# A change to a kernel

A Trainium2 kernel in raw Bass. Each change is traced through the code before it is run; then its result is given, and at the end why.

## The inputs

From the reference program:

~~~python
kernel_name = 'mk_seq_preln_d1_jaxref_r4_7e21e1'
~~~

The reference program's inputs, by name, type and shape:

~~~text
L0_attn_x: float32 [8, 512, 256]
L0_attn_Wq: float32 [256, 256]
L0_attn_Wk: float32 [256, 256]
L0_attn_Wv: float32 [256, 256]
L0_attn_Wo: float32 [256, 256]
L0_attn_norm_w: float32 [256]
L0_ffn_gate_w: float32 [256, 8]
L0_ffn_dense_1_w: float32 [8, 1024, 256]
L0_ffn_dense_1_b: float32 [8, 1024]
L0_ffn_dense_2_w: float32 [8, 256, 512]
L0_ffn_dense_2_b: float32 [8, 256]
~~~

## The kernel

This version passes the check below. Parts that the changes do not touch are left out, as marked.

~~~python
import math
from contextlib import ExitStack
import concourse.bass as bass
from concourse import mybir
ALU = mybir.AluOpType
ACT = mybir.ActivationFunctionType
AX = mybir.AxisListType.X
F32 = mybir.dt.float32
F16 = mybir.dt.float16
I32 = mybir.dt.int32
P = 128
NSEQ, L, D = 8, 512, 256
T = NSEQ * L
C = L // P
KD = D // P
NH = KD
HALF = P // 2
E, FF = 8, 512
FJ = FF // P
RT = 256
SR = RT // P
REGION = T + RT
SPARE = E * REGION
NT = 2 * T // RT + E - 1
ROW = 2 * D + 8
WORDS = ROW // 2
SX = 2.0 ** 11
SW = 2.0 ** 8
SH = 2.0 ** 8
ALPHA, LIMIT = 1.702, 9.0
SILU_MAX = ALPHA * LIMIT / (1 + math.exp(-ALPHA * LIMIT))
EPS_LN, EPS_RMS = 1e-5, 1e-6
WCH = 1024
W1COLS, W2COLS = E * KD * 2 * FF, E * FJ * D
NCH = (W1COLS + W2COLS) // WCH
CPS = NCH // NSEQ
SETUP, ROUTE_A, ROUTE_B, PLAN, WSTEPS = 12, 13, 10, 18, 4
CF = {}
# ... lines 39 to 43 left out
CFN = _at
class Seq:
    def __init__(self, j, c, unroll=2):
        self.j, self.c = j, c
        self.n = unroll * j + c
        self.par = c % 2
        self.half = unroll // 2 * j + c // 2
    def upto(self, per, count=None):
        return self.n * per + (per if count is None else count)
    def upto_half(self, per):
        return self.half * per + per
class Tile(Seq):
    def __init__(self, j, c):
        super().__init__(j, c, 4)
        self.slot = c % 4
        self.turn = j + c // 4
def build_kernel(nc, x, wqkv, wo, norm_w, gate_w, we, b1, b2, cf, ch, pad, out):
    rows_dram = nc.dram_tensor("dispatched_rows", (SPARE + REGION, WORDS), I32).ap()
    with ExitStack() as ctx:
        def sb(name, shape, dt=F32):
            return ctx.enter_context(nc.sbuf_tensor(name, shape, dt))
        def sem(name):
            return ctx.enter_context(nc.semaphore(name))
# ... lines 67 to 83 left out
        qq = sb("qq", [P, NH, L])
        resets = sb("resets", [P, NH * L])
# ... lines 86 to 92 left out
        xn2 = sb("xn2", [P, C, D])
        x2T = sb("x2T", [P, KD, L])
        rows = sb("rows", [P, 2, C, ROW], F16)
        st = sb("st", [P, C, 6])
        st2 = sb("st2", [P, C, 6])
        mv1 = sb("mv1", [P, C, 2])
        mv2 = sb("mv2", [P, C, 2])
        pw = sb("pw", [P, 4, C])
        rs1 = sb("rs1", [P, C])
# ... lines 102 to 123 left out
        ps = ctx.enter_context(nc.psum_tensor("ps", [P, 8, 512], F32))
        def bank(i):
            return ps[:, i, :]
        def bank16(i):
            return ps[:, i, :].bitcast(F16)
        def const(name):
            a, b = CF[name]
            return cfs[:, a:b]
# ... lines 132 to 141 left out
        S = {n: sem(n) for n in names}
        x_in, disp, st_in = ([S[f"{n}{i}"] for i in range(2)] for n in ("x_in", "disp", "st_in"))
        xg_in = [S[f"xg_in{i}"] for i in range(4)]
        rows32 = rows[:].bitcast(F32)
        rows_i = rows[:].bitcast(I32)
        wq_stage = qt[:].rearrange("p a h l -> p (a h l)")[:, 0:3 * KD * D]
        def flat(t):
            names = " ".join("abcde"[:len(t.shape) - 1])
            return t[:].rearrange(f"p {names} -> p ({names})") if len(t.shape) > 2 else t[:]
        def row_buffer(t, i):
            return t[:, i.slot // 2, i.slot % 2 * SR:(i.slot % 2 + 1) * SR]
        def xTm(i):
            return flat(xT)[:, i.par * 4 * RT:(i.par + 1) * 4 * RT].rearrange("p (q t) -> p q t", t=RT)
        def silu_of(i):
            return flat((kk, qq)[i.par]).rearrange("p (q t) -> p q t", t=RT)
        def value_of(i):
            return flat((ff, at)[i.par]).rearrange("p (q t) -> p q t", t=RT)
        def hhl(i):
            return flat((ots, xn2)[i.par]).bitcast(F16).rearrange("p (a q t) -> p a q t", a=2, t=RT)
        def y_of(i):
            return flat(x2T)[:, i.par * SR * D:(i.par + 1) * SR * D].rearrange("p (s d) -> p s d", d=D)
        block = ctx.enter_context(nc.Block())
        x_v = x.rearrange("(s p) d -> p s d", p=P)
        out_v = out.rearrange("(s p) d -> p s d", p=P)
        def wait(eng, name, value):
            if isinstance(value, int) and value <= 0:
                return
            eng.wait_ge(S[name] if isinstance(name, str) else name, value)
        def wait_apart(eng, *waits):
            for name, v in waits:
                wait(eng, name, v)
                if not isinstance(v, int):
                    eng.sem_inc(S["held"], 1)
        def pipelined(eng, first, last, one, unroll=2):
            assert (last - first + 1) % unroll == 0
            with eng.Fori(0, (last - first + 1) // unroll) as j:
                for u in range(unroll):
                    one(j, first + u)
        def stages(c):
            return [0 <= q < NSEQ for q in (c + 2, c + 1, c, c - 1)]
        def iterations(eng, one, first=-2):
            for c in range(first, 1):
                one(0, c)
            pipelined(eng, 1, 4, one)
            for c in range(5, NSEQ + 1):
                one(0, c)
        @block.sync
        def _(sp):
            sp.dma_start(cfs[:], cf).then_inc(S["const_in"], 16)
            sp.dma_start(xs[:, 0], x_v[:, 0:C]).then_inc(x_in[0], 16)
            sp.dma_start(chs[:], ch).then_inc(S["const_in"], 16)
            sp.dma_start(qt[:].rearrange("p a h l -> p (a h l)")[:, 0:3 * KD * D], wqkv).then_inc(S["wq_in"], 16)
            sp.dma_start(xs[:, 1], x_v[:, C:2 * C]).then_inc(x_in[1], 16)
            sp.dma_start(wos[:], wo).then_inc(S["wo_in"], 16)
# ... lines 196 to 204 left out
            sp.wait_ge(S["setup"], 1)
            sp.dma_start(out_v[:, T // P:T // P + SR, :], resets[:, 0:SR * D].rearrange("p (s d) -> p s d", d=D)).then_inc(S["zero_out"], 16)
            def weights_in(m, slot):
                wait_apart(sp, ("we_low", m - 1))
                sp.dma_start(wst[:, slot], we[:, bass.ds(m * WCH, WCH)]).then_inc(st_in[slot], 16)
            weights_in(0, 0)
            weights_in(1, 1)
            def one(j, c):
                b = Seq(j, c)
                def weights(q):
                    if 0 <= c and c * CPS + q + 2 < NCH:
                        weights_in(b.n * CPS + 2 + q, (CPS * c + q) % 2)
                weights(0)
                if c + 3 < NSEQ:
                    a = Seq(j, c + 3)
                    wait_apart(sp, ("xl_ready", b.upto(1, 2)),
                                   ("ss_done", b.upto(1)))
                    sp.dma_start(xs[:, a.par], x_v[:, bass.ds(a.n * C, C)]).then_inc(x_in[a.par], 16)
                if 0 <= c:
                    wait_apart(sp, ("x2_ready", b.upto(C)))
                    sp.dma_start(out_v[:, bass.ds(b.n * C, C)], xr[:]).then_inc(S["x2_out"], 16)
                weights(1)
                weights(2)
                if 0 <= c < NSEQ - 1:
                    wait_apart(sp, ("x2_out", b.upto(16)), ("xn2_ready", b.upto(C)))
                    a = Seq(j, c + 1)
                    sp.dma_start(xr[:], x_v[:, bass.ds(a.n * C, C)]).then_inc(S["xr_in"], 16)
# ... lines 232 to 242 left out
            for i in range(2):
                sp.wait_ge(disp[i], 16 * 2 * C * NSEQ // 2)
            def tile_in(j, c):
                i = Tile(j, c)
                wait_apart(sp, ("tx_done", i.upto(1, -3)),
                               ("meta_ready", i.upto(2, -6)))
                row = sp.value_load(roff[0:1, bass.ds(i.n, 1)], min_val=0, max_val=SPARE)
                sp.dma_start(row_buffer(rows_i, i), rows_dram[bass.ds(row, RT), :].rearrange("(s p) n -> p s n", p=P)).then_inc(xg_in[i.slot], 16)
            for c in range(7):
                tile_in(0, c)
            pipelined(sp, 7, NT - 1, tile_in, 4)
            sp.wait_ge(S["x2_out"], 16 * NSEQ)
            sp.wait_ge(S["zero_out"], 16)
            sp.wait_ge(S["added"], 32 * NT)
        @block.tensor
        def _(pe):
            def chunk(c):
                return slice(c * P, (c + 1) * P)
            def transposed_x(b, part):
                wait(pe, "xT_ready", b.upto(2, 0))
                wait(pe, "x2_ready", b.upto(C, -C))
                wait(pe, ("xh_ready", "xl_ready")[part], b.upto(1))
                for k in range(KD):
                    for c in range(C):
                        mm = pe.transpose(bank16(part)[:, k * L + c * P:k * L + (c + 1) * P],
                                          xhl[:, part, c, k * P:(k + 1) * P], identh)
                mm.then_inc(S["t1_done"], 1)
            def three(o, lhs, rhs):
                terms = [(k, a, c) for k in range(KD) for a, c in ((0, 0), (0, 1), (1, 0))]
                for n, (k, a, c) in enumerate(terms):
                    mm = pe.matmul(o, lhs(a, k), rhs(c, k), start=n == 0, stop=n == len(terms) - 1)
                return mm
            def project_heads(b, which, name):
                for h in range(NH):
                    if which == 1:
                        wait(pe, "v_ready", b.upto(2, h - 1))
                        if h == 0:
                            wait(pe, "xT_ready", b.upto(2))
                    else:
                        wait(pe, "sig_k", b.upto(2 * NH, 2 * h + 2))
                    three(bank(2 + h), lambda a, k: wp[:, a, which, k, h * P:(h + 1) * P],
                          lambda a, k: xT[:, a, k, :]).then_inc(S[name], 1)
            def project_v(b):
                for pair in range(2):
                    wait(pe, "q_done", b.upto(NH, pair + 1))
                    for c in range(2 * pair, 2 * pair + 2):
                        mm = three(bank(2 + pair)[:, c % 2 * D:(c % 2 + 1) * D],
                                   lambda a, k: xT[:, a, k, chunk(c)], lambda a, k: wp[:, a, 2, k, :])
                    mm.then_inc(S["vp_done"], 1)
            def scores(b):
                wait(pe, "qt_ready", b.upto(1))
                wait(pe, "ssv_ready", b.upto(1, 0))
                wait(pe, "route_b", b.upto(ROUTE_B, 2 - 2 * ROUTE_B))
                for h in range(NH):
                    wait(pe, "kt_ready", b.upto(NH, h + 1))
                    for c in range(C):
                        mm = pe.matmul(bank(4 + h)[:, chunk(c)], kk[:, h, chunk(c)], qt[:, b.par, h, chunk(c)],
                                       start=True, stop=True)
                    mm.then_inc(S["a_done"], 1)
            def keys(b):
                for h in range(NH):
                    wait(pe, "sq_ready", b.upto(NH, h + 1 - NH))
                    for c in range(C - 1):
                        mm = pe.transpose(bank(6 + h)[:, chunk(c)], kk[:, h, chunk(c)], ident)
                    mm.then_inc(S["kt_done"], 1)
            def states(b):
                wait(pe, "at_ready", b.upto(2 * NH))
                wait(pe, "kts_ready", b.upto(NH))
                wait(pe, "v_ready", b.upto(2))
                for h in range(NH):
                    for c in range(C - 1):
                        mm = pe.matmul(bank(4 + h)[:, chunk(c)], kTs[:, h, c, :], vv[:, b.par, c, h * P:(h + 1) * P],
                                       start=True, stop=True)
                mm.then_inc(S["kv_done"], 1)
            def outputs(b):
                wait(pe, "sm_ready", b.upto(5))
                for h in range(NH):
                    for c in range(C):
                        mm = pe.matmul(bank(6 + h)[:, chunk(c)], vv[:, b.par, c, h * P:(h + 1) * P], at[:, h, c, :],
                                       start=True, stop=c == 0)
                        if c:
                            mm = pe.matmul(bank(6 + h)[:, chunk(c)], sm[:, c - 1, h, :], qt[:, b.par, h, chunk(c)],
                                           start=False, stop=True)
                    mm.then_inc(S["ot_done"], 1)
            def squares(b):
                wait(pe, "sq_ready", b.upto(NH))
                for c in range(C):
                    for h in range(NH):
                        mm = pe.matmul(bank(4)[:, c:c + 1], xs[:, 1 - b.par].rearrange("p c d -> p (c d)")[:, h * L + c * P:h * L + (c + 1) * P],
                                       const("ones")[:, 0:1], start=h == 0, stop=h == NH - 1)
                mm.then_inc(S["ss_done"], 1)
            def mixed(b, last):
                if not last:
                    wait(pe, "xT_ready", b.upto(2, 4))
                wait(pe, "x2T_ready", b.upto(KD, 0))
                for c in range(C):
                    for h in range(NH):
                        mm = pe.matmul(bank(c // 2)[:, c % 2 * D:(c % 2 + 1) * D], ots[:, h, chunk(c)], wos[:, h, :],
                                       start=h == 0, stop=h == NH - 1)
                    if c % 2:
                        mm.then_inc(S["y_done"], 1)
            def transposed_x2(b, last):
                wait(pe, "xn2_ready", b.upto(C))
                if not last:
                    wait(pe, "xT_ready", b.upto(2, 6))
                for k in range(KD):
                    for c in range(C):
                        mm = pe.transpose(bank(k)[:, chunk(c)], xn2[:, c, k * P:(k + 1) * P], ident)
                    mm.then_inc(S["x2t_done"], 1)
            def gates(b, last=False):
                wait(pe, "x2T_ready", b.upto(KD))
                if not last:
                    wait(pe, "sm_ready", b.upto(5, 10))
                for c in range(C):
                    for k in range(KD):
                        mm = pe.matmul(bank(5)[:, c * E:(c + 1) * E], x2T[:, k, chunk(c)], gws[:, k, :],
                                       start=k == 0, stop=k == KD - 1)
                mm.then_inc(S["lg_done"], 1)
            def ranks(b):
                wait(pe, "route_a", b.upto(ROUTE_A))
                for c in range(C):
                    for d in range(c + 1):
                        mm = pe.matmul(bank(5)[:, 64 + c * E:64 + (c + 1) * E], upper if d == c else ones16, msel[:, d, :],
                                       start=d == 0, stop=d == c)
                for d in range(C):
                    mm = pe.matmul(bank(5)[:, 128:128 + E], ones16, msel[:, d, :], start=d == 0, stop=d == C - 1)
                mm.then_inc(S["rk_done"], 1)
            def one(j, c):
                n, p, m, r = stages(c)
                a1, a, b, z = (Seq(j, c + 2 - q) for q in range(4))
                if r:
                    transposed_x2(z, last=not p)
                if p:
                    project_heads(a, 1, "kp_done")
                if r:
                    gates(z, last=not m)
                if m:
                    outputs(b)
                if r:
                    ranks(z)
                if p:
                    project_heads(a, 0, "qp_done")
                if m:
                    squares(b)
                    mixed(b, last=not p)
                if p:
                    project_v(a)
                if p:
                    scores(a)
                    keys(a)
                if n:
                    transposed_x(a1, 0)
                    transposed_x(a1, 1)
                if p:
                    states(a)
            pe.wait_ge(S["const_in"], 32)
            pe.wait_ge(S["small_in"], 64)
            pe.wait_ge(S["split_low"], 1)
            one(0, -2)
            one(0, -1)
            pe.wait_ge(S["setup"], SETUP)
            iterations(pe, one, 0)
            def tile_transposed(i):
                wait(pe, xg_in[i.slot], i.turn * 16 + 16)
                wait(pe, "xtc_ready", i.upto(1, -1))
                for part in range(2):
                    for k in range(KD):
                        for s in range(SR):
                            mm = pe.transpose(bank16(4 + i.par)[:, (2 * part + k) * RT + s * P:(2 * part + k) * RT + (s + 1) * P],
                                              row_buffer(rows, i)[:, s, part * D + k * P:part * D + (k + 1) * P], identh)
                mm.then_inc(S["tx_done"], 1)
            def up(i, e):
                pe.wait_ge(S["xtc_ready"], i.upto(1))
                for j in range(FJ):
                    wait(pe, "sv_ready", i.upto(2 * FJ, 2 * j + 2 - 2 * FJ))
                    for g in range(2):
                        terms = [(k, a, c) for k in range(KD) for a, c in ((0, 0), (0, 1), (1, 0))]
                        for n, (k, a, c) in enumerate(terms):
                            lhs = wes[:, a, bass.ds(e * (KD * 2 * FF) + (k * 2 * FF + g * FF + j * P), P)]
                            mm = pe.matmul(bank(j)[:, g * RT:(g + 1) * RT], lhs, xTm(i)[:, 2 * c + k, :],
                                           start=n == 0, stop=n == len(terms) - 1)
                    mm.then_inc(S["g1_done"], 1)
            def down(i, e):
                pe.wait_ge(S["h_ready"], i.upto(4))
                wait(pe, "y_ready", i.upto(SR, -SR))
                for s in range(SR):
                    o = bank(6 + i.par)[:, s * D:(s + 1) * D]
                    pe.matmul(o, ones2[0:2, :], b2s[0:2, bass.ds(e * D, D)], start=True, stop=False)
                    for j in range(FJ):
                        for a, c in ((0, 0), (1, 0), (0, 1)):
                            rhs = wes[:, c, bass.ds(e * (FJ * D) + (W1COLS + j * D), D)]
                            mm = pe.matmul(o, hhl(i)[:, a, j, s * P:(s + 1) * P], rhs, start=False, stop=j == FJ - 1 and (a, c) == (0, 1))
                mm.then_inc(S["g2_done"], 1)
            def tile(j, c, t=True, u=True, d=True):
                i = Tile(j, c)
                if t:
                    tile_transposed(Tile(j, c + 1))
                if u:
                    up(i, pe.value_load(etab[0:1, bass.ds(i.n, 1)], min_val=0, max_val=E - 1))
                if d:
                    z = Tile(j, c - 1)
                    down(z, pe.value_load(etab[0:1, bass.ds(z.n, 1)], min_val=0, max_val=E - 1))
# ... lines 445 to 453 left out
        def _(act):
            act.wait_ge(S["wq_in"], 16)
            act.activation(wq_stage, wq_stage, ACT.Copy, scale=SW).then_inc(S["split_high"], 1)
            act.wait_ge(S["split_high"], 1)
            act.activation(wp[:, 0].rearrange("p q k d -> p (q k d)"), wq_stage, ACT.Copy).then_inc(S["split_high"], 1)
            def split_weights(b, q, slot):
                m = b.n * CPS + q
                act.wait_ge(st_in[slot], (CPS * b.j + (CPS * b.c + q) // 2) * 16 + 16)
                act.activation(wst[:, slot], wst[:, slot], ACT.Copy, scale=SW).then_inc(S["we_scaled"], 1)
                act.wait_ge(S["we_scaled"], m + 1)
                act.activation(wes[:, 0, bass.ds(m * WCH, WCH)], wst[:, slot], ACT.Copy).then_inc(S["we_high"], 1)
            def high(a):
                wait(act, "xn_ready", a.upto(C))
                wait(act, "t1_done", a.upto(2, -1))
                act.activation(xhl[:, 0], xs[:, a.par], ACT.Copy).then_inc(S["xh_ready"], 1)
            def transposed(a, part):
                wait(act, "t1_done", a.upto(2, part + 1))
                wait(act, "vp_done", a.upto(2, 0))
                act.activation(xT[:, part], bank16(part).rearrange("p (k t) -> p k t", t=L), ACT.Copy)\
                    .then_inc(S["xT_ready"], 1)
            def one(j, c):
                n, p, m, r = stages(c)
                a1, a, b, z = (Seq(j, c + 2 - q) for q in range(4))
                slot = lambda q: (CPS * c + q) % 2
                if r:
                    for k in range(KD):
                        act.wait_ge(S["x2t_done"], z.upto(KD, k + 1))
                        wait(act, "lg_done", z.upto(1, 0))
                        act.activation(x2T[:, k], bank(k), ACT.Copy).then_inc(S["x2T_ready"], 1)
                    wait(act, disp[z.par], z.half * (2 * C * 16))
                    act.activation(rows[:, z.par, :, 0:D], xn2[:], ACT.Copy).then_inc(S["rowhi_ready"], 1)
                if p:
                    for h in range(NH):
                        act.wait_ge(S["kp_done"], a.upto(NH, h + 1))
                        if h == 0:
                            wait(act, "kt_ready", a.upto(NH, 0))
                        act.activation(ff[:, h * L:(h + 1) * L], bank(2 + h), ACT.Sigmoid, scale=1 / (SX * SW)).then_inc(S["sig_k"], 1)
                        wait(act, "kt_done", a.upto(NH, 0))
                        act.activation(kk[:, h], bank(2 + h), ACT.Sigmoid, scale=-1 / (SX * SW)).then_inc(S["sig_k"], 1)
                    act.wait_ge(S["sig_k"], a.upto(2 * NH))
                    act.activation(ff[:], ff[:], ACT.Sigmoid).then_inc(S["dec_ready"], 1)
                if m:
                    split_weights(b, 0, slot(0))
                    sq = xs[:, 1 - b.par].rearrange("p c d -> p (c d)")
                    for h in range(NH):
                        act.wait_ge(S["ot_done"], b.upto(NH, h + 1))
                        wait(act, "y_done", b.upto(2, 0))
                        act.activation(ots[:, h], bank(6 + h), ACT.Copy).then_inc(S["ots_ready"], 1)
                        act.activation(sq[:, h * L:(h + 1) * L], bank(6 + h), ACT.Square).then_inc(S["sq_ready"], 1)
                if r:
                    act.wait_ge(S["route_a"], z.upto(ROUTE_A))
                    for i, sign in enumerate((1, -1)):
                        act.activation(wsig[:, i], rc[:, 6], ACT.Sigmoid, scale=sign / SX).then_inc(S["wsig_ready"], 1)
                if p:
                    for h in range(NH):
                        act.wait_ge(S["qp_done"], a.upto(NH, h + 1))
                        wait(act, "qt_ready", a.upto(1, 0))
                        act.activation(qq[:, h], bank(2 + h), ACT.Sigmoid, scale=1 / (SX * SW)).then_inc(S["sig_q"], 1)
                if m:
                    for q in range(1, CPS):
                        split_weights(b, q, slot(q))
                if p:
                    for pair in range(2):
                        act.wait_ge(S["vp_done"], a.upto(2, pair + 1))
                        act.activation(vv[:, a.par, 2 * pair:2 * pair + 2].rearrange("p c d -> p (c d)"), bank(2 + pair), ACT.Copy,
                                       scale=1 / (SX * SW)).then_inc(S["v_ready"], 1)
                if n:
                    wait(act, "xn_ready", a1.upto(C))
                    wait(act, "t1_done", a1.upto(2, -1))
                    act.activation(xhl[:, 0], xs[:, a1.par], ACT.Copy).then_inc(S["xh_ready"], 1)
                if p:
                    for h in range(NH):
                        wait(act, "kt_done", a.upto(NH, h + 1))
                        act.activation(kTs[:, h], bank(6 + h)[:, 0:(C - 1) * P].rearrange("p (c t) -> p c t", t=P),
                                       ACT.Copy).then_inc(S["kts_ready"], 1)
                if n:
                    transposed(a1, 0)
                    transposed(a1, 1)
            for c in range(-2, 3):
                one(0, c)
            pipelined(act, 3, 4, one)
            for c in range(5, NSEQ + 1):
                one(0, c)
            act.wait_ge(S["setup"], SETUP)
            def tile(j, c, t=True, u=True):
                i = Tile(j, c)
                if t:
                    a = Tile(j, c + 1)
                    act.wait_ge(S["tx_done"], a.upto(1))
                    wait(act, "g1_done", a.upto(FJ, -FJ))
                    act.activation(xTm(a), bank16(4 + a.par).rearrange("p (q t) -> p q t", t=RT), ACT.Copy).then_inc(S["xtc_ready"], 1)
                if u:
                    e = act.value_load(etab[0:1, bass.ds(i.n, 1)], min_val=0, max_val=E - 1)
                    wait(act, "h_ready", i.upto(4, -4))
                    for q in range(FJ):
                        act.wait_ge(S["g1_done"], i.upto(FJ, q + 1))
                        act.activation(silu_of(i)[:, q, :], bank(q)[:, 0:RT], ACT.Silu, bias=b1s[:, bass.ds(e * 2 * FJ + q, 1)],
                                       scale=ALPHA / (SX * SW)).then_inc(S["sv_ready"], 1)
                        act.activation(value_of(i)[:, q, :], bank(q)[:, RT:2 * RT], ACT.Identity,
                                       bias=b1s[:, bass.ds(e * 2 * FJ + (FJ + q), 1)],
                                       scale=SH / (ALPHA * SX * SW)).then_inc(S["sv_ready"], 1)
            tile(0, -1, u=False)
            tile(0, 0)
# ... lines 557 to 562 left out
        def _(dve):
            def row_stats(b, src, st_, mv_, stats_sem, mv_sem):
                for c in range(C):
                    dve.bn_stats(st_[:, c, :], src[:, c, :]).then_inc(S[stats_sem], 1)
                wait_apart(dve, (S[stats_sem], b.upto(C)))
                for c in range(C):
                    dve.bn_aggr(mv_[:, c, :], st_[:, c, :]).then_inc(S[mv_sem], 1)
            def stats1(a):
                dve.wait_ge(x_in[a.par], a.upto_half(16))
                row_stats(a, xs[:, a.par], st, mv1, "ln1_stats", "ln1_mv")
            def normalise1(a):
                dve.wait_ge(S["rstd1"], a.upto(1))
                for c in range(C):
                    dve.tensor_scalar(xs[:, a.par, c], xs[:, a.par, c], mv1[:, c, 0:1], rs1[:, c:c + 1], ALU.subtract, ALU.mult)\
                        .then_inc(S["xn_ready"], 1)
            def decays(a):
                d = ff[:].rearrange("p (g s t) -> p g s t", s=2, t=HALF)
                starts = ff[:].rearrange("p (g t) -> p g t", t=HALF)[:, :, 0]
                dve.wait_ge(S["dec_ready"], a.upto(1))
                dve.tensor_copy(resets[:].rearrange("p (g t) -> p g t", t=HALF)[:, :, 0], starts).then_inc(S["scan_prep"], 1)
                dve.wait_ge(S["scan_prep"], a.upto(2, 1))
                dve.memset(starts, 0.0).then_inc(S["scan_prep"], 1)
                dve.wait_ge(S["scan_prep"], a.upto(2))
                dve.tensor_tensor_scan(ff[:], ff[:], resets[:], 0.0, ALU.mult, ALU.add).then_inc(S["scan_done"], 1)
                dve.wait_ge(S["scan_done"], a.upto(1))
                dve.tensor_copy(dmid[:], d[:, :, 0, HALF - 1]).then_inc(S["mid_done"], 1)
                dve.tensor_copy(dend[:], d[:, :, 1, HALF - 1]).then_inc(S["mid_done"], 1)
                dve.wait_ge(S["mid_done"], a.upto(3, 2))
                dve.reciprocal(rmid[:], dmid[:]).then_inc(S["rmid_done"], 1)
                dv, mv = dend[:].rearrange("p (h c) -> p h c", c=C), dmid[:].rearrange("p (h c) -> p h c", c=C)
                dve.tensor_tensor(gg[:], dv[:, :, 0:C - 1], mv[:, :, 1:C], ALU.mult).then_inc(S["mid_done"], 1)
                dve.wait_ge(S["rmid_done"], a.upto(1))
                dve.tensor_tensor(d[:, :, 0, :], d[:, :, 0, :], rmid[:].unsqueeze(2).broadcast_to((P, NH * C, HALF)), ALU.mult)\
                    .then_inc(S["e_done"], 1)
            def keys_queries(a):
                for h in range(NH):
                    dve.wait_ge(S["sig_q"], a.upto(NH, h + 1))
                    dve.scalar_tensor_tensor(out=qq[:, h], in0=bank(2 + h), scalar=1 / (SX * SW), in1=qq[:, h],
                                             op0=ALU.mult, op1=ALU.mult).then_inc(S["q_done"], 1)
                dve.wait_ge(S["q_done"], a.upto(NH))
                dve.wait_ge(S["e_done"], a.upto(1))
                dve.tensor_tensor(flat(qt)[:, a.par * NH * L:(a.par + 1) * NH * L], flat(qq), ff[:], ALU.mult).then_inc(S["qt_ready"], 1)
                dve.wait_ge(S["qt_ready"], a.upto(1))
                for h in range(NH):
                    f = ff[:, h * L:(h + 1) * L]
                    dve.reciprocal(f, f).then_inc(S["re_done"], 1)
            def masks(b):
                wait(dve, "ot_done", b.upto(NH, 0))
                m = const("mask")
                for h in range(NH):
                    dve.wait_ge(S["a_done"], b.upto(NH, h + 1))
                    sc = bank(4 + h).rearrange("p (c t) -> p c t", t=P)
                    dve.tensor_tensor(at[0:HALF, h], sc[0:HALF], m[0:HALF].unsqueeze(1).broadcast_to((HALF, C, P)), ALU.mult)\
                        .then_inc(S["at_ready"], 1)
                    dve.tensor_tensor(at[HALF:P, h, :, HALF:P], sc[HALF:P, :, HALF:P],
                                      m[HALF:P, HALF:P].unsqueeze(1).broadcast_to((HALF, C, HALF)), ALU.mult).then_inc(S["at_ready"], 1)
            def states(b):
                dve.wait_ge(S["kv_done"], b.upto(1))
                kv = ps[:, 4:4 + NH, :]
                g = lambda c: gg[:, :, c:c + 1].broadcast_to((P, NH, P))
                dve.tensor_tensor(sm[:, 0], kv[:, :, 0:P], g(0), ALU.mult).then_inc(S["sm_ready"], 1)
                for c in (1, 2):
                    dve.wait_ge(S["sm_ready"], b.upto(5, 2 * c - 1))
                    dve.tensor_tensor(smt[:], kv[:, :, c * P:(c + 1) * P], sm[:, c - 1], ALU.add).then_inc(S["sm_ready"], 1)
                    dve.wait_ge(S["sm_ready"], b.upto(5, 2 * c))
                    dve.tensor_tensor(sm[:, c], smt[:], g(c), ALU.mult).then_inc(S["sm_ready"], 1)
            def over_experts(v):
                return v.unsqueeze(2).broadcast_to((P, C, E))
            def over_tokens(v):
                return v.unsqueeze(1).broadcast_to((P, C, E))
            def chain(name, z, per):
                k = [0]
                def step(ins, hold=True):
                    ins.then_inc(S[name], 1)
                    k[0] += 1
                    if hold:
                        dve.wait_ge(S[name], z.upto(per, k[0]) if z else k[0])
                    return k[0]
                return step, k
            def route_a(z):
                dve.wait_ge(S["lg_done"], z.upto(1))
                step, k = chain("route_a", z, ROUTE_A)
                logits = bank(5)[:, 0:C * E].rearrange("p (c e) -> p c e", e=E)
                for n, src in ((0, logits), (1, rt[:, 2])):
                    step(dve.tensor_reduce(rc[:, 2 * n], src, AX, ALU.max))
                    step(dve.tensor_tensor(rt[:, 0], src, over_experts(rc[:, 2 * n]), ALU.is_equal))
                    step(dve.tensor_tensor(rt[:, 0], rt[:, 0], over_tokens(const("tie")), ALU.mult))
                    step(dve.tensor_reduce(rc[:, 2 * n + 1], rt[:, 0], AX, ALU.max))
                    step(dve.tensor_tensor(rt[:, 1 + 2 * n], rt[:, 0], over_experts(rc[:, 2 * n + 1]), ALU.is_equal))
                    if n == 0:
                        step(dve.scalar_tensor_tensor(out=rt[:, 2], in0=rt[:, 1], scalar=-3e38, in1=logits, op0=ALU.mult, op1=ALU.add))
                step(dve.tensor_tensor(rc[:, 6], rc[:, 0], rc[:, 2], ALU.subtract), hold=False)
                step(dve.tensor_tensor(msel[:], rt[:, 1], rt[:, 3], ALU.add), hold=False)
                assert k[0] == ROUTE_A
            def route_b(z):
                dve.wait_ge(S["rowhi_ready"], z.upto(1))
                dve.wait_ge(S["rk_done"], z.upto(1))
                step, k = chain("route_b", z, ROUTE_B)
                rank = bank(5)[:, 64:64 + C * E].rearrange("p (c e) -> p c e", e=E)
                step(dve.tensor_tensor(rt[:, 4], rank, over_tokens(cnt[:]), ALU.add))
                step(dve.tensor_tensor(cnt[:], cnt[:], bank(5)[:, 128:128 + E], ALU.add))
                for n in range(2):
                    step(dve.tensor_tensor(rt[:, 5], rt[:, 4], rt[:, 1 + 2 * n], ALU.mult))
                    step(dve.tensor_reduce(rc[:, 4 + n], rt[:, 5], AX, ALU.add))
                step(dve.tensor_copy(dest[:, z.par], rc[:, 4:6]), hold=False)
                dve.wait_ge(S["wsig_ready"], z.upto(2))
                words = rows32[:, z.par]
                step(dve.tensor_scalar(words[:, :, D + 3], rc[:, 1], -1.0, float(E), ALU.mult, ALU.add), hold=False)
                step(dve.tensor_scalar(words[:, :, D + 1], wsig[:, 1], 1 / (SH * SW), None, ALU.mult))
                step(dve.scalar_tensor_tensor(out=words[:, :, D + 2], in0=wsig[:, 0], scalar=1 / (SH * SW), in1=words[:, :, D + 1],
                                              op0=ALU.mult, op1=ALU.subtract), hold=False)
                assert k[0] == ROUTE_B
            def residual(b):
                dve.wait_ge(S["rms_ready"], b.upto(1))
                dve.wait_ge(S["xr_in"], b.upto(16))
                for c in range(C):
                    if c % 2 == 0:
                        dve.wait_ge(S["y_done"], b.upto(2, c // 2 + 1))
                    dve.scalar_tensor_tensor(out=xr[:, c], in0=bank(c // 2)[:, c % 2 * D:(c % 2 + 1) * D], scalar=rms[:, c:c + 1],
                                             in1=xr[:, c], op0=ALU.mult, op1=ALU.add).then_inc(S["x2_ready"], 1)
            def normalise2(b):
                dve.wait_ge(S["rstd2"], b.upto(1))
                wait(dve, "x2t_done", b.upto(KD, 0))
                wait(dve, "rowlo_ready", b.upto(1, 0))
                for c in range(C):
                    dve.tensor_scalar(xn2[:, c], xr[:, c], mv2[:, c, 0:1], rs2[:, c:c + 1], ALU.subtract, ALU.mult)\
                        .then_inc(S["xn2_ready"], 1)
            def one(j, c):
                n, p, m, r = stages(c)
                a1, a, b, z = (Seq(j, c + 2 - q) for q in range(4))
                if m:
                    states(b)
                if n:
                    stats1(a1)
                if r:
                    route_a(z)
                if p:
                    decays(a)
                if r:
                    route_b(z)
                if m:
                    dve.wait_ge(S["ss_done"], b.upto(1))
                    dve.tensor_scalar(ssv[:], bank(4)[:, 0:C], 1 / D, EPS_RMS, ALU.mult, ALU.add).then_inc(S["ssv_ready"], 1)
                if p:
                    keys_queries(a)
                if n:
                    normalise1(a1)
                if m:
                    residual(b)
                if m:
                    dve.wait_ge(S["x2_ready"], b.upto(C))
                    row_stats(b, xr, st2, mv2, "ln2_stats", "ln2_mv")
                if p:
                    masks(a)
                if m:
                    normalise2(b)
            step, k = chain("setup", None, 0)
            step(dve.memset(resets[:], 0.0), hold=False)
            step(dve.memset(at[HALF:P, :, :, 0:HALF], 0.0), hold=False)
            step(dve.memset(ones2[:], SW), hold=False)
            one(0, -2)
            dve.wait_ge(S["split_high"], 2)
            dve.tensor_tensor(wp[:, 1].rearrange("p q k d -> p (q k d)"), wq_stage, wp[:, 0].rearrange("p q k d -> p (q k d)"),
                              ALU.subtract).then_inc(S["split_low"], 1)
            dve.wait_ge(S["const_in"], 32)
            dve.wait_ge(S["small_in"], 64)
            dve.wait_ge(S["wo_in"], 32)
            step(dve.tensor_copy(cnt[:], const("base")), hold=False)
            for h in range(NH):
                step(dve.tensor_scalar(wos[:, h], wos[:, h], nws[:, h:h + 1], None, ALU.mult), hold=False)
            b1v = b1s[:].rearrange("p (e g j) -> p e g j", g=2, j=FJ)
            step(dve.tensor_scalar(b1v[:, :, 0], b1v[:, :, 0], ALPHA, None, ALU.mult), hold=False)
            step(dve.tensor_scalar(b1v[:, :, 1], b1v[:, :, 1], 1.0, SH / ALPHA, ALU.add, ALU.mult), hold=False)
            b2v = flat(vv)[0:2, :]
            step(dve.tensor_scalar(b2v, b2v, SH, None, ALU.mult))
            step(dve.tensor_copy(b2s[:], b2v))
            step(dve.scalar_tensor_tensor(out=b2s[:], in0=b2s[:], scalar=cfs[0:2, CF["low"][0]:CF["low"][1]], in1=b2v,
                                          op0=ALU.mult, op1=ALU.add), hold=False)
            dve.wait_ge(S["zero_out"], 16)
            step(dve.memset(resets[:, 0:1], 0.0), hold=False)
            assert k[0] == SETUP
            iterations(dve, one, -1)
            step, k = chain("plan_done", None, 0)
            ptile = flat(x2T)[:, 0:3 * NT * E].rearrange("p (a t e) -> p a t e", a=3, e=E)
            cols = lambda v: v.unsqueeze(1).broadcast_to((P, NT, E))
            tiles = lambda v: v.unsqueeze(2).broadcast_to((P, NT, E))
            step(dve.tensor_copy(plani[:, 2], cnt[:]))
            step(dve.tensor_tensor(plan[:, 0], cnt[:], const("base"), ALU.subtract))
            step(dve.tensor_scalar(plani[:, 0], plan[:, 0], float(RT - 1), None, ALU.add))
            step(dve.tensor_scalar(plani[:, 1], plani[:, 0], RT.bit_length() - 1, None, ALU.logical_shift_right))
            step(dve.tensor_copy(plan[:, 0], plani[:, 1]))
            step(dve.tensor_tensor_scan(plan[:, 1], const("ones"), plan[:, 0], 0.0, ALU.mult, ALU.add))
# ... lines 755 to 764 left out
            step(dve.tensor_tensor(pt[:, 1], pt[:, 1], pt[:, 3], ALU.add))
            step(dve.tensor_scalar(roff[:], pt[:, 1], float(SPARE), None, ALU.add), hold=False)
            step(dve.tensor_scalar(etab[:], pt[:, 0], float(E - 1), None, ALU.min), hold=False)
            assert k[0] == PLAN
            def tile(j, c, u=True, d=True):
# ... lines 770 to 796 left out
            tile(0, NT, u=False)
        @block.gpsimd
        def _(pool):
            pool.wait_ge(S["const_in"], 32)
            def rstd(b, mv_, var_sem, out_, out_sem, mv_sem):
                wait_apart(pool, (S[mv_sem], b.upto(C)))
                pool.tensor_scalar(pw[:, 0], mv_[:, :, 1], EPS_LN, None, ALU.add).then_inc(S[var_sem], 1)
                pool.wait_ge(S[var_sem], b.upto(2, 1))
                pool.tensor_tensor(pw[:, 1], pw[:, 0], const("half"), ALU.pow).then_inc(S[var_sem], 1)
                wait_apart(pool, (S[var_sem], b.upto(2)))
                pool.tensor_scalar(out_[:], pw[:, 1], SX, None, ALU.mult).then_inc(S[out_sem], 1)
            def one(j, c):
                n, p, m, r = stages(c)
                a1, a, b, z = (Seq(j, c + 2 - q) for q in range(4))
                if r:
                    wait_apart(pool, ("rowhi_ready", z.upto(1)))
                    pool.tensor_tensor(rows[:, z.par, :, D:2 * D], xn2[:], rows[:, z.par, :, 0:D], ALU.subtract).then_inc(S["rowlo_ready"], 1)
                    at_ = CF["tok"][0]
                    pool.tensor_copy(rows_i[:, z.par, :, D], cfs[:].bitcast(I32)[:, bass.ds(z.n * C + at_, C)]).then_inc(S["tok_ready"], 1)
                if n:
                    rstd(a1, mv1, "ln1_var", rs1, "rstd1", "ln1_mv")
                def dispatch(c_):
                    for i in range(2):
                        pool.indirect_dma_start(rows_dram, bass.IndirectOffsetOnAxis(ap=dest[:, z.par, i, c_:c_ + 1], axis=0),
                                                rows_i[:, z.par, c_, :], None).then_inc(disp[z.par], 16)
                def divided_keys(h):
                    pool.wait_ge(S["re_done"], a.upto(NH, h + 1))
                    pool.tensor_tensor(kk[:, h], kk[:, h], ff[:, h * L:(h + 1) * L], ALU.mult).then_inc(S["kt_ready"], 1)
                def low_parts(q):
                    m, slot = b.n * CPS + q, (CPS * c + q) % 2
                    pool.wait_ge(S["we_high"], m + 1)
                    pool.tensor_tensor(wes[:, 1, bass.ds(m * WCH, WCH)], wst[:, slot], wes[:, 0, bass.ds(m * WCH, WCH)],
                                       ALU.subtract).then_inc(S["we_low"], 1)
                if m:
                    low_parts(0)
                if m:
                    pool.wait_ge(S["ssv_ready"], b.upto(1))
                    pool.tensor_tensor(rms[:], ssv[:], const("half"), ALU.pow).then_inc(S["rms_ready"], 1)
                if r:
                    wait_apart(pool, ("route_b", z.upto(ROUTE_B)), ("rowlo_ready", z.upto(1)), ("tok_ready", z.upto(1)))
                    dispatch(0)
                    dispatch(1)
                if p:
                    divided_keys(0)
                if r:
                    dispatch(2)
                if p:
                    divided_keys(1)
                if n:
                    wait_apart(pool, ("xh_ready", a1.upto(1)), ("t1_done", a1.upto(2, 0)))
                    pool.tensor_tensor(xhl[:, 1], xs[:, a1.par], xhl[:, 0], ALU.subtract).then_inc(S["xl_ready"], 1)
                if m:
                    rstd(b, mv2, "ln2_var", rs2, "rstd2", "ln2_mv")
                if r:
                    dispatch(3)
                if m:
                    for q in range(1, CPS):
                        low_parts(q)
            iterations(pool, one)
            pool.wait_ge(S["plan_done"], PLAN)
            pool.wait_ge(S["x2_out"], 16 * NSEQ)
            pool.wait_ge(S["zero_out"], 16)
            def tile(j, c, u=True, d=True):
                i, z = Tile(j, c), Tile(j, c - 1)
                if u:
                    wait_apart(pool, (xg_in[i.slot], i.turn * 16 + 16),
# ... lines 863 to 893 left out
    def put(name, v):
        a, b = CF[name]
        cf[:, a:b] = v
# ... lines 897 to 913 left out
def kernel(L0_attn_x, L0_attn_Wq, L0_attn_Wk, L0_attn_Wv, L0_attn_Wo, L0_attn_norm_w, L0_ffn_gate_w,
# ... lines 915 to 918 left out
    def halves(w):
        return np.asarray(w).T.reshape(KD, P, D).transpose(1, 0, 2)
# ... lines 921 to 933 left out
    args = [nc.dram_tensor(n, a.shape, mybir.dt.from_np(a.dtype), kind="ExternalInput").ap() for n, a in arrays.items()]
    args.append(nc.dram_tensor("out", (T + RT, D), F32, kind="ExternalOutput").ap())
# ... lines 936 to 939 left out
~~~

## The check

Each version is built for the chip and then run in the instruction-level simulator with its race detector on. The run must end, and the outputs must be finite and agree with the reference within bounds. A version can fail by a data race, a semaphore race, a deadlock, NaN or inf, wrong values, a read of memory that it has not written, or a refusal by the build. The simulator fills memory that was never written with NaN and refuses most reads of bytes that still belong to an earlier tile. The race detector takes semaphore waits and drains, with what follows from them, as order. Queue order serves between TensorE's matmuls and transposes, except in the row-tile case below; on another engine it does not order a compute instruction's write after an earlier compute instruction's read, whatever the distance. It also counts as data races, when nothing orders them, two engines on one PSUM bank and 32-partition quadrant, reads included; two matmuls from different row tiles of one tiling mode into one bank and quadrant; and two Pool instructions in which different Q7 cores both read or both write the same 16 partitions, the cores being counted from each operand's start partition. A wait on an engine's compute instruction covers its earlier compute instructions. Most reads of SBUF or PSUM bytes last written under another tensor's name are refused, padding included.

## Change 1, to the kernel above

~~~diff
--- before.py
+++ after.py
@@ -178,8 +178,8 @@
                 for u in range(unroll):
                     one(j, first + u)
         def stages(c):
-            return [0 <= q < NSEQ for q in (c + 2, c + 1, c, c - 1)]
-        def iterations(eng, one, first=-2):
+            return [0 <= q < NSEQ for q in (c + 3, c + 2, c + 1, c, c - 1)]
+        def iterations(eng, one, first=-3):
             for c in range(first, 1):
                 one(0, c)
             pipelined(eng, 1, 4, one)
@@ -368,20 +368,19 @@
                     mm = pe.matmul(bank(5)[:, 128:128 + E], ones16, msel[:, d, :], start=d == 0, stop=d == C - 1)
                 mm.then_inc(S["rk_done"], 1)
             def one(j, c):
-                n, p, m, r = stages(c)
-                a1, a, b, z = (Seq(j, c + 2 - q) for q in range(4))
+                t, n, p, m, r = stages(c)
+                a2, a1, a, b, z = (Seq(j, c + 3 - q) for q in range(5))
+                if p:
+                    project_heads(a, 1, "kp_done")
                 if r:
                     transposed_x2(z, last=not p)
-                if p:
-                    project_heads(a, 1, "kp_done")
-                if r:
                     gates(z, last=not m)
+                if p:
+                    project_heads(a, 0, "qp_done")
                 if m:
                     outputs(b)
                 if r:
                     ranks(z)
-                if p:
-                    project_heads(a, 0, "qp_done")
                 if m:
                     squares(b)
                     mixed(b, last=not p)
@@ -472,16 +471,9 @@
                 act.activation(xT[:, part], bank16(part).rearrange("p (k t) -> p k t", t=L), ACT.Copy)\
                     .then_inc(S["xT_ready"], 1)
             def one(j, c):
-                n, p, m, r = stages(c)
-                a1, a, b, z = (Seq(j, c + 2 - q) for q in range(4))
+                t, n, p, m, r = stages(c)
+                a2, a1, a, b, z = (Seq(j, c + 3 - q) for q in range(5))
                 slot = lambda q: (CPS * c + q) % 2
-                if r:
-                    for k in range(KD):
-                        act.wait_ge(S["x2t_done"], z.upto(KD, k + 1))
-                        wait(act, "lg_done", z.upto(1, 0))
-                        act.activation(x2T[:, k], bank(k), ACT.Copy).then_inc(S["x2T_ready"], 1)
-                    wait(act, disp[z.par], z.half * (2 * C * 16))
-                    act.activation(rows[:, z.par, :, 0:D], xn2[:], ACT.Copy).then_inc(S["rowhi_ready"], 1)
                 if p:
                     for h in range(NH):
                         act.wait_ge(S["kp_done"], a.upto(NH, h + 1))
@@ -490,8 +482,22 @@
                         act.activation(ff[:, h * L:(h + 1) * L], bank(2 + h), ACT.Sigmoid, scale=1 / (SX * SW)).then_inc(S["sig_k"], 1)
                         wait(act, "kt_done", a.upto(NH, 0))
                         act.activation(kk[:, h], bank(2 + h), ACT.Sigmoid, scale=-1 / (SX * SW)).then_inc(S["sig_k"], 1)
+                if r:
+                    for k in range(KD):
+                        act.wait_ge(S["x2t_done"], z.upto(KD, k + 1))
+                        wait(act, "lg_done", z.upto(1, 0))
+                        act.activation(x2T[:, k], bank(k), ACT.Copy).then_inc(S["x2T_ready"], 1)
+                if p:
                     act.wait_ge(S["sig_k"], a.upto(2 * NH))
                     act.activation(ff[:], ff[:], ACT.Sigmoid).then_inc(S["dec_ready"], 1)
+                if r:
+                    wait(act, disp[z.par], z.half * (2 * C * 16))
+                    act.activation(rows[:, z.par, :, 0:D], xn2[:], ACT.Copy).then_inc(S["rowhi_ready"], 1)
+                if p:
+                    for h in range(NH):
+                        act.wait_ge(S["qp_done"], a.upto(NH, h + 1))
+                        wait(act, "qt_ready", a.upto(1, 0))
+                        act.activation(qq[:, h], bank(2 + h), ACT.Sigmoid, scale=1 / (SX * SW)).then_inc(S["sig_q"], 1)
                 if m:
                     split_weights(b, 0, slot(0))
                     sq = xs[:, 1 - b.par].rearrange("p c d -> p (c d)")
@@ -504,11 +510,6 @@
                     act.wait_ge(S["route_a"], z.upto(ROUTE_A))
                     for i, sign in enumerate((1, -1)):
                         act.activation(wsig[:, i], rc[:, 6], ACT.Sigmoid, scale=sign / SX).then_inc(S["wsig_ready"], 1)
-                if p:
-                    for h in range(NH):
-                        act.wait_ge(S["qp_done"], a.upto(NH, h + 1))
-                        wait(act, "qt_ready", a.upto(1, 0))
-                        act.activation(qq[:, h], bank(2 + h), ACT.Sigmoid, scale=1 / (SX * SW)).then_inc(S["sig_q"], 1)
                 if m:
                     for q in range(1, CPS):
                         split_weights(b, q, slot(q))
@@ -594,7 +595,7 @@
                 dve.wait_ge(S["rmid_done"], a.upto(1))
                 dve.tensor_tensor(d[:, :, 0, :], d[:, :, 0, :], rmid[:].unsqueeze(2).broadcast_to((P, NH * C, HALF)), ALU.mult)\
                     .then_inc(S["e_done"], 1)
-            def keys_queries(a):
+            def queries(a):
                 for h in range(NH):
                     dve.wait_ge(S["sig_q"], a.upto(NH, h + 1))
                     dve.scalar_tensor_tensor(out=qq[:, h], in0=bank(2 + h), scalar=1 / (SX * SW), in1=qq[:, h],
@@ -602,6 +603,7 @@
                 dve.wait_ge(S["q_done"], a.upto(NH))
                 dve.wait_ge(S["e_done"], a.upto(1))
                 dve.tensor_tensor(flat(qt)[:, a.par * NH * L:(a.par + 1) * NH * L], flat(qq), ff[:], ALU.mult).then_inc(S["qt_ready"], 1)
+            def inverse_decays(a):
                 dve.wait_ge(S["qt_ready"], a.upto(1))
                 for h in range(NH):
                     f = ff[:, h * L:(h + 1) * L]
@@ -688,38 +690,41 @@
                     dve.tensor_scalar(xn2[:, c], xr[:, c], mv2[:, c, 0:1], rs2[:, c:c + 1], ALU.subtract, ALU.mult)\
                         .then_inc(S["xn2_ready"], 1)
             def one(j, c):
-                n, p, m, r = stages(c)
-                a1, a, b, z = (Seq(j, c + 2 - q) for q in range(4))
-                if m:
-                    states(b)
-                if n:
-                    stats1(a1)
+                t, n, p, m, r = stages(c)
+                a2, a1, a, b, z = (Seq(j, c + 3 - q) for q in range(5))
+                if p:
+                    decays(a)
                 if r:
                     route_a(z)
                 if p:
-                    decays(a)
+                    queries(a)
                 if r:
                     route_b(z)
                 if m:
                     dve.wait_ge(S["ss_done"], b.upto(1))
                     dve.tensor_scalar(ssv[:], bank(4)[:, 0:C], 1 / D, EPS_RMS, ALU.mult, ALU.add).then_inc(S["ssv_ready"], 1)
                 if p:
-                    keys_queries(a)
+                    inverse_decays(a)
                 if n:
                     normalise1(a1)
                 if m:
                     residual(b)
+                if p:
+                    masks(a)
                 if m:
                     dve.wait_ge(S["x2_ready"], b.upto(C))
                     row_stats(b, xr, st2, mv2, "ln2_stats", "ln2_mv")
-                if p:
-                    masks(a)
+                if t:
+                    stats1(a2)
                 if m:
                     normalise2(b)
+                if p:
+                    states(a)
             step, k = chain("setup", None, 0)
             step(dve.memset(resets[:], 0.0), hold=False)
             step(dve.memset(at[HALF:P, :, :, 0:HALF], 0.0), hold=False)
             step(dve.memset(ones2[:], SW), hold=False)
+            one(0, -3)
             one(0, -2)
             dve.wait_ge(S["split_high"], 2)
             dve.tensor_tensor(wp[:, 1].rearrange("p q k d -> p (q k d)"), wq_stage, wp[:, 0].rearrange("p q k d -> p (q k d)"),
@@ -739,7 +744,7 @@
             step(dve.scalar_tensor_tensor(out=b2s[:], in0=b2s[:], scalar=cfs[0:2, CF["low"][0]:CF["low"][1]], in1=b2v,
                                           op0=ALU.mult, op1=ALU.add), hold=False)
             dve.wait_ge(S["zero_out"], 16)
-            step(dve.memset(resets[:, 0:1], 0.0), hold=False)
+            step(dve.memset(resets[:, 0:1], 0.0))
             assert k[0] == SETUP
             iterations(dve, one, -1)
             step, k = chain("plan_done", None, 0)
@@ -806,15 +811,13 @@
                 wait_apart(pool, (S[var_sem], b.upto(2)))
                 pool.tensor_scalar(out_[:], pw[:, 1], SX, None, ALU.mult).then_inc(S[out_sem], 1)
             def one(j, c):
-                n, p, m, r = stages(c)
-                a1, a, b, z = (Seq(j, c + 2 - q) for q in range(4))
+                t, n, p, m, r = stages(c)
+                a2, a1, a, b, z = (Seq(j, c + 3 - q) for q in range(5))
                 if r:
                     wait_apart(pool, ("rowhi_ready", z.upto(1)))
                     pool.tensor_tensor(rows[:, z.par, :, D:2 * D], xn2[:], rows[:, z.par, :, 0:D], ALU.subtract).then_inc(S["rowlo_ready"], 1)
                     at_ = CF["tok"][0]
                     pool.tensor_copy(rows_i[:, z.par, :, D], cfs[:].bitcast(I32)[:, bass.ds(z.n * C + at_, C)]).then_inc(S["tok_ready"], 1)
-                if n:
-                    rstd(a1, mv1, "ln1_var", rs1, "rstd1", "ln1_mv")
                 def dispatch(c_):
                     for i in range(2):
                         pool.indirect_dma_start(rows_dram, bass.IndirectOffsetOnAxis(ap=dest[:, z.par, i, c_:c_ + 1], axis=0),
@@ -847,6 +850,8 @@
                     pool.tensor_tensor(xhl[:, 1], xs[:, a1.par], xhl[:, 0], ALU.subtract).then_inc(S["xl_ready"], 1)
                 if m:
                     rstd(b, mv2, "ln2_var", rs2, "rstd2", "ln2_mv")
+                if t:
+                    rstd(a2, mv1, "ln1_var", rs1, "rstd1", "ln1_mv")
                 if r:
                     dispatch(3)
                 if m:
~~~

### Trace

**Step 1. Hunks in order.**
- `stages` returns five flags, adding c+3. The `iterations` default first trip is -3.
- PE `one`: K heads (banks 2, 3) go before `transposed_x2` (banks 0, 1) and `gates` (bank 5). Q heads go before `outputs` and `ranks`.
- ACT `one`: K sigmoids first, then x2T copies, second ff sigmoid, row-high copy and Q sigmoids, then `split_weights` and ots/sq.
- DVE: `keys_queries` is split into `queries` and `inverse_decays`. New order: decays, route_a, queries, route_b, ssv, inverse_decays, normalise1, residual, masks, stats2, `stats1(a2)`, normalise2, `states(a)`. `one(0, -3)` is added, and the last setup step now holds.
- Pool: the ln1 `rstd` works on a2, after the ln2 `rstd`.

**Step 2. Trip bounds.** Flag t holds for c = -3..4.
- DVE runs -3 and -2 explicitly, then -1 onward. Pool runs from -3 by default.
- ACT starts at -2 and PE at -2; neither does t work.
- In the Fori, static c is 1, 2 and real c is 1..4, so a2 = 4..7, all valid. At c = 5 t is false and n (sequence 7) is true.
- SP's loop call is left out. Its body loads sequence c+3, and sequences 0 and 1 are loaded up front, so its first useful trip is -1.

**Step 3. Start-up.** DVE trip -3 does `stats1` for sequence 0 (`x_in[0]` ≥ 16), giving ln1_mv = 4. Pool trip -3 gives rstd1 = 1. DVE trip -2 runs `normalise1(0)` on rstd1 ≥ 1, then `stats1(1)` on `x_in[1]` ≥ 16; Pool trip -2 gives rstd1 = 2, which `normalise1(1)` uses in trip -1. In trip -1 `stats1(2)` needs `x_in[0]` ≥ 32 (half = 1). SP loads that after xl_ready ≥ 1, which Pool raises in trip -2. This does not stall.

**Step 4. Does `stats1(a2)` close a cycle in a middle trip?** Take c = 2, sequence 5, xs slot 1.
- SP waits in `weights(0)` for we_low ≥ 3·2+1 = 7 (NCH = 24, CPS = 3), then xl_ready ≥ 4 and ss_done ≥ 3.
- we_low 7 is Pool's `low_parts(0)`, after ACT `split_weights(b, 0)`, whose chunk 6 was loaded in SP trip 1. ACT reaches it after the Q sigmoids, which need PE's Q heads and the previous qt_ready.
- ss_done 3 is PE `squares(2)`, after `outputs` and `ranks`. `ranks` needs route_a, early on DVE.
- None of these waits on DVE work behind `stats1(a2)`.

SP's previous trip ends on xn2_ready for sequence 1, which DVE raised in its own trip 1. No cycle.

**Step 5. mv1, st, rs1, pw.** `normalise1(a1)` reads mv1 and rs1, and now `stats1(a2)` rewrites mv1 in the same trip. Is that write ordered after the read? `bn_aggr` follows `wait_apart(dve, (S[stats_sem], b.upto(C)))`, a wait on DVE instructions issued after `normalise1`, and such a wait covers earlier ones. Pool writes rs1 after ln1_mv, later still on DVE. Pool's old mv1 read is closed by rstd1. For pw, the ln2 `rstd` waits its second var increment before its last multiply. The ln1 call then rewrites pw[:, 0], whose reader is finished, and writes pw[:, 1] after its own ln1_var wait, which covers that multiply.

**Step 6. Early `states(a)`.** At c = 2 it writes sm for sequence 3 in the same trip in which PE `outputs(2)` reads sm. DVE waits kv_done ≥ 4, and PE's `states(3)` is after `outputs(2)`; `masks(3)` also waited ot_done ≥ 6. gg is rewritten by the next `decays`, after its waits on scan_prep and mid_done, both on later DVE instructions. PE `gates` writes bank 5 after `z.upto(5, 10)`: at c = 3, z = 2, 20 = 5·4, all of states(3). Bank 4 is next written by `squares(3)`, behind sq_ready, ot_done and sm_ready.

**Step 7. PSUM after the PE reorder.**
- K heads on banks 2, 3 wait v_ready ≥ 2n-1 and 2n, the last ACT reads. Q heads wait sig_k 2h+2 and `project_v` waits q_done.
- Banks 0, 1: `transposed_x2(1)` at c = 2 waits xT_ready ≥ 8, ACT's copies of sequence 3. `mixed` waits x2T_ready. `transposed_x` waits x2_ready 4(c+1).
- Bank 5: `ranks` waits all of route_a; `scores` waits the first two route_b steps and ssv_ready.
- Banks 6, 7: `outputs` waits sm_ready, which implies kts_ready through kv_done. `keys` waits sq_ready.

Each bank has its wait; the Trainium skill's PSUM page asks for exactly this guard by bank and quadrant.

**Step 8. Can the new ACT and DVE orders deadlock?** `decays` needs dec_ready. ACT first needs x2t_done, from PE after K heads, with xn2_ready from the previous trip. `gates` then needs x2T_ready and the previous trip's sm_ready. `route_a` gets lg_done. `queries` gets sig_q before ACT touches ots. `route_b` needs rk_done and wsig_ready; ACT reaches wsig after `outputs`, and needs only route_a. Pool's `divided_keys` follows route_b and re_done. `scores` then runs, `masks` follows, and ACT's kTs copy needs xn_ready, raised before `masks`. `residual` needs xr_in, behind SP's `weights(2)` of the previous trip: `low_parts(2)`, after the previous `rstd(a2)`, also finished. Acyclic.

**Step 9. SBUF reuse under the moved blocks.**
- ff: K sigmoids wait the previous kt_ready. `inverse_decays` begins with qt_ready, so the read of ff by the qt multiply is over.
- qq waits the previous qt_ready; kk waits kt_done.
- qt slot a.par: its last reader `outputs(c-1)` precedes qp_done on PE, which leads to sig_q.
- xn2: `normalise2` waits x2t_done and rowlo_ready, the latter following the row-high read.
- wsig: ACT waits route_a(z), later on DVE than the old reads.
- xs: Square writes the slot of sequence c+1. ot_done(c) follows PE's wait for that sequence's xl_ready, and the reload waits ss_done.
- resets: `decays` now follows setup directly. Its first copy overwrites column 0 after the memset, and the step that now holds (setup ≥ 12) orders it and the b2v reads.

**Step 10. Last trips.** c = 7: p false; `gates(6)` waits sm_ready 40 = 5·8, reached in trip 6. c = 8: only r. `gates(7, last)` relies on x2T_ready, behind `normalise2(7)`, itself after route_b(6) and all `states`. The plan rewrites x2T after route_a(7) waited lg_done. Constants and parts of the tile phase are left out, but the diff does not alter them.

**Step 11. Weighing.** No printed access is left unordered. The riskiest is the mv1 overwrite in `stats1(a2)` after `normalise1(a1)`, closed by the ln1_stats wait in `row_stats`; next is the early sm write, closed by `dve.wait_ge(S["kv_done"], b.upto(1))`. The arithmetic is the same, only reordered. The forecast is a pass, with the unseen SP loop call as the residual doubt.

Verdict before the run: it passes the check (chance of passing: 88 in 100).

### Result

The version passed the check.

## Why change 1 passed

A near version failed with a data race:

~~~text
RaceCondition: Single-core race (core 0)
WRITE(resets) without proper synchronization with prior op WRITE(resets) which is DVE instruction #33, but this WRITE is only synchronized with DVE instructions through #31.
Prior Instruction I-7262 : DVE Memset wait:S[zero_out]>=16 out=[dt.float32@resets_set:[[1024, 128], [1, 1]]] mode=Const constant=0  update:S[setup]++1
Current Instruction I-7264 : DVE TensorCopy wait:S[dec_ready]>=1 out=[dt.float32@resets_set:[[1024, 128], [64, 16]]] in=[dt.float32@ff_set:[[1024, 128], [64, 16]]]  update:S[scan_prep]++1
~~~

From that version to this one:

~~~diff
--- before.py
+++ after.py
@@ -745,5 +745,5 @@
                                           op0=ALU.mult, op1=ALU.add), hold=False)
             dve.wait_ge(S["zero_out"], 16)
-            step(dve.memset(resets[:, 0:1], 0.0), hold=False)
+            step(dve.memset(resets[:, 0:1], 0.0))
             assert k[0] == SETUP
             iterations(dve, one, -1)
~~~

The most exposed place is `resets` on DVE. After the change `one(j, c)` opens with `decays(a)`. In trip -1 flags t, n and p hold, so nothing on DVE stands between the last setup step, `step(dve.memset(resets[:, 0:1], 0.0))`, and the first `tensor_copy` into `resets`, which also writes column 0. The old order put `stats1(a1)` first, and its `wait_apart(dve, (S[stats_sem], b.upto(C)))` waits on DVE instructions issued after the memset, so it covered the memset.

The near version kept `hold=False`. Its message names exactly this pair: the Memset that waits `S[zero_out]>=16` (DVE instruction #33) and the TensorCopy that waits `S[dec_ready]>=1`, synchronised with DVE only through #31. The `dec_ready` wait on ACT does not reach back to #33.

Without `hold=False`, `step` calls `dve.wait_ge(S[name], ...)` for setup 12, which covers the memset. The rule: issue order on VectorE does not by itself order two writes; a wait does. It comes from the check's description and the message; the VectorE page supports it for a read after a write only.

The moved `stats1(a2)` and `states(a)` are closed by the `ln1_stats` and `kv_done` waits.

On a chip. No chip run of this version is shown, and a pass in the simulator leaves that open.

The trace in hindsight. The forecast was right. The deciding point is the last item of step 9, where the setup ≥ 12 wait orders the memset before the copy; step 11 ranks mv1 and sm as riskiest and leaves this one out.

In step 6, the claim that bank 4 is next written by `squares(3)` stands. Recounted: SETUP is 12, and NCH = (8·2·2·512 + 8·4·256)/1024 = 24, so CPS = 3. `gates(2)` waits sm_ready 5·2+10 = 20, and `transposed_x2(1)` waits xT_ready 2·1+6 = 8. 

Steps 2 to 4 lean on the left-out SP loop call, a doubt the pass settles. Step 10 leaves the tile phase unseen, and the pass settles that as well.

To carry over. When blocks on VectorE are reordered, find the first instruction now following each setup write made without a wait, and check that a wait covering that write still comes before the next access to the same bytes.
